# A change to a kernel

A Trainium2 kernel in raw Bass. Each change is traced through the code before it is run; then its result is given, and at the end why.

## The inputs

From the reference program:

~~~python
kernel_name = 'mk_conv_preact_d4_conv_nchw16_29c659'
~~~

The reference program's inputs, by name, type and shape:

~~~text
x: float32 [1, 16, 2048, 2048]
L0_conv_weights: float32 [15, 16, 16]
L0_conv_bias: float32 [15]
L1_conv_weights: float32 [15, 16, 16]
L1_conv_bias: float32 [15]
L2_conv_weights: float32 [15, 16, 16]
L2_conv_bias: float32 [15]
L3_conv_weights: float32 [15, 16, 16]
L3_conv_bias: float32 [15]
~~~

## The kernel

This version passes the check below. Parts that the changes do not touch are left out, as marked.

~~~python
from contextlib import ExitStack
import numpy as np
import concourse.bass as bass
from concourse import mybir
LAYERS = 4
CH = 16
BLK = 128
PAIR = 2 * CH
SUB = 4
RANGE = 64
WROWS = 2
WIDE = PAIR * WROWS
COLS = BLK // WIDE
CHUNKS = RANGE // WROWS
REGIONS = CHUNKS // COLS
BANK_REGIONS = 4
SUMS = 20
TWO = 2 * WIDE + 1
VW = CHUNKS // 2 * TWO
ROWS = 6 * CH
FEATS = 5 * CH
EPS = 1e-5
V_SLOTS = 4
U_, V_, E_, B_, P_, Q_ = (slice(CH * k, CH * k + CH) for k in range(6))
(D_DIA, D_GAM, D_TRACE, D_RHO, D_TOTAL, R_DIA, SWAP, R_GAM, SAME, S_DIA, S_GAM, ALL_TRACE, R_RHO, S_RHO,
 ALL_TOTAL) = range(15)
def pair_tiles(n):
    return [(r, J) for r in range(n // RANGE) for J in range(r * RANGE // BLK, n // BLK)]
def strips(n):
    groups = n // SUB
    out = [[(0, 0, 0, n)]]
    for q in range(1, groups // 2):
        out.append([(0, q, SUB * q, n - SUB * q), (n - SUB * q, groups - q, n - SUB * q, SUB * q)])
    return out + [[(0, groups // 2, n // 2, n // 2)]]
def lay_out(x):
    n = x.shape[2]
    x = x[0]
    xt = np.ascontiguousarray(x.transpose(0, 2, 1))
    tiles = pair_tiles(n)
    v = np.zeros((len(tiles), BLK, CHUNKS // 2, TWO), np.float32)
    v[:, :, :, WIDE] = 1.0
    row, col = np.arange(RANGE)[:, None], np.arange(BLK)[None]
    for t, (r, J) in enumerate(tiles):
        rows, cols = slice(r * RANGE, (r + 1) * RANGE), slice(J * BLK, (J + 1) * BLK)
        for h, a in enumerate((x, xt)):
            blk = a[:, rows, cols]
            if r * RANGE // BLK == J:
                i, j = row + r * RANGE, col + J * BLK
                blk = np.where((i <= j if h == 0 else i < j)[None], blk, np.float32(0))
            blk = blk.reshape(CH, CHUNKS // 2, 2, WROWS, BLK).transpose(4, 1, 2, 0, 3)
            for k in range(2):
                at = k * (WIDE + 1) + h * CH * WROWS
                v[t, :, :, at:at + CH * WROWS] = blk[:, :, k].reshape(BLK, CHUNKS // 2, CH * WROWS)
    z = np.zeros((len(strips(n)), 2, CH, SUB, n), np.float32)
    for q, strip in enumerate(strips(n)):
        for at, g, j, width in strip:
# ... lines 57 to 59 left out
def as_units(z):
    count, _, n = z.shape
    twos = z[:count - 1].reshape(count // 2, 2, BLK, n).transpose(0, 2, 1, 3)
    return np.ascontiguousarray(twos).reshape(count // 2, BLK, 2 * n), np.ascontiguousarray(z[count - 1, :, 0:n // 2])
# ... lines 64 to 72 left out
        for at, g, j, width in strip:
# ... lines 74 to 79 left out
def constants(n):
    eye = np.eye
    part = np.arange(BLK)
    half, chan_of, sub_of = part // (CH * SUB), part // SUB % CH, part % SUB
    v_half, v_chan = part % WIDE // (CH * WROWS), part // WROWS % CH
    v_sub = part // WIDE * WROWS + part % WROWS
    sign = np.where(half == 0, 1., -1.)
    v_sign = np.where(v_half == 0, 1., -1.)
    r, o = np.arange(ROWS)[:, None], np.arange(ROWS)[None]
# ... lines 89 to 92 left out
    own_chan = (chan_of[:, None] == np.arange(CH)).astype(np.float64)
    def gram_place(first, weight):
        m = np.zeros((BLK, FEATS))
        m[:, first:first + CH] = (v_chan[:, None] == np.arange(CH)) * weight[:, None] / (2. * n * n)
        return m
    def channel_spread(first, weight):
        m = np.zeros((FEATS, BLK))
        m[first:first + CH] = own_chan.T * weight / 2
        return m
# ... lines 102 to 126 left out
    where, at = {}, 0
# ... lines 128 to 133 left out
def build(nc, n, v, twos, half, dia, dia_pair, weights, biases, const_f32, twos_out, half_out, out_dia, where):
    F32 = mybir.dt.float32
    ALU, ACT, AX = mybir.AluOpType, mybir.ActivationFunctionType, mybir.AxisListType
    nb = n // BLK
    nr = n // RANGE
    groups = n // SUB
    per_block = BLK // SUB
    tiles = pair_tiles(n)
    last_of_range = {r: t for t, (r, J) in enumerate(tiles)}
    todo = strips(n)
    half_strip = len(todo) - 1
    units = [(2 * d, 2 * d + 1) for d in range(half_strip // 2)]
    units.insert(4, (half_strip,))
    order = [(u, k, q) for u, unit in enumerate(units) for k, q in enumerate(unit)]
    BANK = min(512, n)
# ... lines 149 to 151 left out
    with ctx:
        def sb(name, shape, dt=F32):
            return ctx.enter_context(nc.sbuf_tensor(name, shape, dt))
        def sem(name):
            return ctx.enter_context(nc.semaphore(name))
        Z_OWN = 17
        early = sb("early", [BLK, V_SLOTS * VW])
        ring_own = sb("ring_own", [BLK, Z_OWN, n])
        vbuf = early[:, :].rearrange("p (s w) -> p s w", s=V_SLOTS)
# ... lines 161 to 163 left out
        after = min(V_SLOTS * VW // n, 8) // 2
        reuse = after - 1
        TWOS = own_twos + after
# ... lines 167 to 169 left out
        def home(u):
            if units[u] == (half_strip,):
                return half_buf, TWOS, 0
            d = units[u][0] // 2
            return two_buf[d % TWOS], d % TWOS, d // TWOS
        def strip_buf(u, k):
            return home(u)[0] if units[u] == (half_strip,) else home(u)[0][:, k * n:(k + 1) * n]
        const = sb("const", [BLK, const_f32.shape[1]])
        col_sum = sb("col_sum", [BLK, nb, PAIR])
        part_sum = sb("part_sum", [BLK, SUMS, PAIR])
        row_sum = sb("row_sum", [BLK, groups])
        row_term = row_sum
        stage_buf = sb("stage", [BLK, max(2 * REGIONS * WIDE, n, nb * FEATS + SUB * BLK)])
        stage = stage_buf[:, 0:2 * REGIONS * WIDE].rearrange("p (s m w) -> p s m w", s=2, m=REGIONS)
        f1s = stage_buf[:, 0:nb * FEATS].rearrange("p (b f) -> p b f", f=FEATS)
        coef_s = stage_buf[0:FEATS, nb * FEATS:nb * FEATS + SUB * BLK].rearrange("f (a m) -> f a m", a=SUB)
        col_term = stage_buf[:, 0:n]
        gram_all = sb("gram_all", [BLK, REGIONS, max(WIDE, 48)])
# ... lines 188 to 193 left out
        bias_sb = sb("bias_sb", [1, LAYERS, 15])
        beta = sb("beta", [1, LAYERS])
        step_m = sb("step_m", [97, LAYERS, ROWS])
        step_mean = sb("step_mean", [97, LAYERS, ROWS])
# ... lines 198 to 215 left out
        wsize = LAYERS * 6 * ROWS
        place_size = 2 * wsize + 4 * LAYERS * CH
        early_size = place_size + LAYERS * 15 * CH + 2 * nb * FEATS + LAYERS * ROWS
        early_slots = -(-early_size // n)
        early_use = ring_own[:, Z_OWN - early_slots:, :].rearrange("p s w -> p (s w)")
        place_buf = early_use[0:CH, 0:place_size]
        at = place_size + LAYERS * 15 * CH
        wt = early_use[0:CH, place_size:at].rearrange("p (l k o) -> p l k o", l=LAYERS, k=15)
        dia2 = early_use[:, at:at + nb * FEATS].rearrange("p (b f) -> p b f", f=FEATS)
        dia2s = early_use[:, at + nb * FEATS:at + 2 * nb * FEATS].rearrange("p (b f) -> p b f", f=FEATS)
        brow = early_use[0:1, at + 2 * nb * FEATS:early_size].rearrange("p (l r) -> p l r", l=LAYERS)
        place = [place_buf[:, m * wsize:(m + 1) * wsize].rearrange("p (l r o) -> p l r o", l=LAYERS, r=6)
                 for m in range(2)]
        wtmp = place_buf[:, 2 * wsize:place_size].rearrange("p (k l o) -> p k l o", k=4, l=LAYERS)
        ps = ctx.enter_context(nc.psum_tensor("ps", [BLK, 8, 512], F32))
        def regions(r):
            half = ps[:, r % 2 * 4:r % 2 * 4 + 4, 0:BANK_REGIONS * (WIDE + 2)]
            return half.rearrange("p b (m w) -> p b m w", m=BANK_REGIONS)
        dia_acc = ps[0:FEATS, 0, 512 - FEATS:512]
        def c(name):
            rows, at, width = where[name]
            return const[0:rows, at:at + width]
        ident, sub = c("ident"), c("sub")
        def by_channel(s):
            slot = vbuf[:, s]
            return bass.AP(slot.tensor, slot.offset, [list(slot.ap[0]), [WROWS, PAIR], [TWO, CHUNKS // 2],
                                                      [WIDE + 1, 2], [1, WROWS]])
        v_in = [sem(f"v_in{s}") for s in range(V_SLOTS)]
        z_in = [sem(f"z_in{s}") for s in range(TWOS + 1)]
        z_out = [sem(f"z_out{s}") for s in range(TWOS + 1)]
        const_in, dia_loaded, weights_in = sem("const_in"), sem("dia_loaded"), sem("weights_in")
        dia_scaled, dia_multiplied, dia_cov_done = sem("dia_scaled"), sem("dia_multiplied"), sem("dia_cov_done")
        gram_done, summed, sum_added = sem("gram_done"), sem("summed"), sem("sum_added")
        gram_staged, sums_taken, gram_added = sem("gram_staged"), sem("sums_taken"), sem("gram_added")
        place_done, matrices_in, beta_done = sem("place_done"), sem("matrices_in"), sem("beta_done")
        pool_own, dve_own = sem("pool_own"), sem("dve_own")
        to_pe, from_pe = sem("to_pe"), sem("from_pe")
# ... lines 253 to 258 left out
        def _(sp):
            def load(u):
                buf, s, _ = home(u)
                sp.dma_start(buf, half if s == TWOS else twos[units[u][0] // 2]).then_inc(z_in[s], 16)
            for t in range(len(tiles)):
                if t >= V_SLOTS:
                    sp.wait_ge(gram_done, t - V_SLOTS + 1)
                    sp.wait_ge(summed, t - V_SLOTS + 1)
                sp.dma_start(vbuf[:, t % V_SLOTS], v[t]).then_inc(v_in[t % V_SLOTS], 16)
                if t == V_SLOTS - 1:
                    for layer in range(LAYERS):
                        sp.dma_start(wt[:, layer], weights[layer].rearrange("k c o -> c k o")).then_inc(weights_in, 16)
                        sp.dma_start(bias_sb[:, layer],
                                     biases[layer].rearrange("(z k) -> z k", z=1)).then_inc(weights_in, 16)
                    sp.dma_start(const[:, :], const_f32).then_inc(const_in, 16)
                    sp.dma_start(dia2[:, :, :], dia_pair).then_inc(dia_loaded, 16)
                    sp.dma_start(dia_in[:, :, :], dia).then_inc(dia_loaded, 16)
                if t == len(tiles) // 2:
                    sp.wait_ge(place_done, 1)
                    for m, dst in enumerate((step_m, step_mean)):
                        for rb in range(6):
                            sp.dma_start(dst[rb * CH:(rb + 1) * CH], place[m][:, :, rb, :]).then_inc(matrices_in, 16)
                    sp.wait_ge(beta_done, 1)
                    sp.dma_start(step_mean[96:97], brow[:, :, :]).then_inc(matrices_in, 16)
            sp.wait_ge(matrices_in, 16 * 13)
            sp.wait_ge(dia_cov_done, 1)
            for u in range(own_twos + 1):
                load(u)
            sp.wait_ge(gram_done, len(tiles))
            sp.wait_ge(summed, len(tiles))
            for u in range(own_twos + 1, len(units)):
                _, s, turn = home(u)
                if turn == 0 and s >= own_twos + reuse:
                    sp.wait_ge(col_term_done, 1)
                    sp.wait_ge(row_term_done, 1)
                    sp.wait_ge(dia_ready, 1)
                if turn:
                    sp.wait_ge(z_out[s], 16 * turn)
                load(u)
            for s in range(TWOS):
                sp.wait_ge(z_out[s], 16 * len(range(s, half_strip // 2, TWOS)))
            sp.wait_ge(z_out[TWOS], 16)
            sp.wait_ge(dia_out, 16 * 4)
        @block.gpsimd
        def _(pool):
            own = [0]
            def link(ins):
                own[0] += 1
                ins.then_inc(pool_own, 1)
                pool.wait_ge(pool_own, own[0])
            def add_gram(r):
                pool.wait_ge(gram_staged, r + 1)
                if r:
                    pool.wait_ge(gram_added, r)
                nc.gpsimd.tensor_tensor(gram_all[:, :, 0:WIDE], gram_all[:, :, 0:WIDE], stage[:, r % 2],
                                        ALU.add).then_inc(gram_added, 1)
            link(nc.gpsimd.memset(gram_all[:, :, :], 0.0))
            link(nc.gpsimd.memset(col_sum[:, :, :], 0.0))
            pool.wait_ge(weights_in, 16 * 2 * LAYERS)
            coefs, mean_coefs = place
            def w(k):
                return wt[:, :, k, :]
            def put(dst, a, b, op=ALU.add):
                link(nc.gpsimd.tensor_tensor(dst, a, b, op))
            def neg(dst, a):
                link(nc.gpsimd.tensor_scalar(dst, a, -1.0, None, ALU.mult))
            link(nc.gpsimd.memset(coefs, 0.0))
            link(nc.gpsimd.memset(mean_coefs, 0.0))
            UR, VR, ER, BR, PR, QR = range(6)
# ... lines 328 to 355 left out
            mb = mean_coefs
            def more(rb, cols, a, op=ALU.add):
                put(mb[:, :, rb, cols], mb[:, :, rb, cols], a, op)
            for rb, r, s_ in ((UR, R_RHO, S_RHO), (VR, R_GAM, S_GAM), (ER, R_DIA, S_DIA)):
# ... lines 360 to 374 left out
            own[0] += 1
            nc.gpsimd.tensor_tensor(mb[:, :, BR, E_], mb[:, :, BR, E_], td, ALU.subtract).then_inc(pool_own, 1)
            pool.wait_ge(pool_own, own[0])
            nc.gpsimd.memset(col[:, 7:8], 0.0).then_inc(place_done, 1)
            for t, (r, J) in enumerate(tiles):
                pool.wait_ge(summed, t + 1)
                if t:
                    pool.wait_ge(sum_added, t)
                nc.gpsimd.tensor_tensor(col_sum[:, J], col_sum[:, J], part_sum[:, t % SUMS], ALU.add).then_inc(sum_added, 1)
                if last_of_range[r] == t and r:
                    add_gram(r - 1)
            add_gram(nr - 1)
        @block.scalar
        def _(act):
            for r in range(nr):
                act.wait_ge(gram_done, last_of_range[r] + 1)
                if r >= 2:
                    act.wait_ge(gram_added, r - 1)
                nc.scalar.activation(stage[:, r % 2].rearrange("p (b m) w -> p b m w", m=BANK_REGIONS),
                                     regions(r)[:, :, :, 1:1 + WIDE], ACT.Copy).then_inc(gram_staged, 1)
                for k in range(COLS):
                    lanes = slice(k * WIDE, (k + 1) * WIDE)
                    at = 0 if k % 2 else WIDE + 1
                    last = nc.scalar.activation(
                        row_sum[lanes, r * REGIONS:(r + 1) * REGIONS].rearrange("p (b m) -> p b m", m=BANK_REGIONS),
                        regions(r)[lanes, :, :, at], ACT.Copy)
                last.then_inc(sums_taken, 1)
                if r == 1:
                    act.wait_ge(dia_multiplied, 1)
                    nc.scalar.activation(dia_cov[:, :], dia_acc, ACT.Copy).then_inc(dia_cov_done, 1)
            def root(layer):
                act.wait_ge(root_in, layer + 1)
                nc.scalar.activation(col[:, 4:5], col[:, 3:4], ACT.Sqrt).then_inc(root_out, 1)
            root(0)
            act.wait_ge(f2_ready, 1)
            for b in range(banks):
                last = nc.scalar.activation(f2[:, b * BANK:(b + 1) * BANK], ps[0:FEATS, 4 + b, 0:BANK], ACT.Copy)
            last.then_inc(f2_done, 1)
            for layer in range(1, LAYERS):
                root(layer)
            act.wait_ge(terms_ready, 2)
            nc.scalar.activation(col_term[:, :].rearrange("p (b w) -> p b w", b=banks),
                                 ps[:, 4:4 + banks, 0:BANK], ACT.Copy).then_inc(col_term_done, 1)
            for p, (u, k, q) in enumerate(order):
                buf, s, _ = home(u)
                if k == len(units[u]) - 1:
                    act.wait_ge(finished, p + 1)
                    act.dma_start(half_out if s == TWOS else twos_out[units[u][0] // 2], buf).then_inc(z_out[s], 16)
                if q == half_strip:
                    act.wait_ge(dia_taken, 1)
                    for m in range(4):
                        act.dma_start(out_dia[m], dia_sb[32 * m:32 * m + CH, :]).then_inc(dia_out, 16)
        @block.vector
        def _(dve):
            own = [0]
            def link(ins):
                own[0] += 1
                ins.then_inc(dve_own, 1)
                dve.wait_ge(dve_own, own[0])
            tt = nc.vector.tensor_tensor
            for t in range(len(tiles)):
                s = t % V_SLOTS
                dve.wait_ge(v_in[s], 16 * (t // V_SLOTS + 1))
                if t >= SUMS:
                    dve.wait_ge(sum_added, t - SUMS + 1)
                nc.vector.tensor_reduce(part_sum[:, t % SUMS], by_channel(s), AX.XYZ, ALU.add).then_inc(summed, 1)
                if t == 4:
                    dve.wait_ge(const_in, 16)
                    dve.wait_ge(dia_loaded, 32)
                    tt(dia2s[:, :, :], dia2[:, :, :], c("dia_scale").unsqueeze(1).to_broadcast([BLK, nb, FEATS]),
                       ALU.mult).then_inc(dia_scaled, 1)
                if t == 8:
                    dve.wait_ge(weights_in, 16 * 2 * LAYERS)
                    link(nc.vector.tensor_reduce(beta[:, :], bias_sb[:, :, :], AX.X, ALU.add))
                    link(nc.vector.memset(brow[:, :, :], 0.0))
                    nc.vector.tensor_copy(brow[:, :, 0:4 * CH],
                                          beta[:, :].unsqueeze(2).to_broadcast([1, LAYERS, 4 * CH])).then_inc(beta_done, 1)
                    link(nc.vector.memset(rs[:, :, :], 0.0))
                    link(nc.vector.memset(normed[:, :], 0.0))
                    nc.vector.memset(normed[96:97, FEATS:FEATS + 1], 1.0)
                    nc.vector.memset(m80[:, :, :], 0.0)
                    link(nc.vector.memset(mean_row[:, :], 0.0))
            dve.wait_ge(sum_added, len(tiles))
            dve.wait_ge(gram_done, len(tiles))
            dve.wait_ge(sums_taken, nr)
            dve.wait_ge(matrices_in, 16 * 13)
            tt(spread, row_sum[:, :].unsqueeze(2).to_broadcast([BLK, groups, SUB]),
               c("v_sub").unsqueeze(1).to_broadcast([BLK, groups, SUB]), ALU.mult).then_inc(to_pe, 1)
            nc.vector.tensor_copy(f1[:, :, 2 * CH:3 * CH], dia_in[:, :, :])
            dve.wait_ge(gram_added, nr)
            link(nc.vector.tensor_reduce(gram[:, :], gram_all[:, :, 0:WIDE].rearrange("p m w -> p w m"), AX.X, ALU.add))
            g3 = gram[:, :].rearrange("p (c a) -> p c a", a=WROWS)
            nc.vector.memset(ones, 1.0)
# ... lines 468 to 471 left out
            tt(rs[:, 1, 4 * CH:], gram_own[:, 0:CH], gram_own[:, CH:], ALU.subtract)
            dve.wait_ge(from_pe, 1)
            by_row = ps[:, 0, 0:nb * PAIR].rearrange("p (b c) -> p b c", c=PAIR)
            tt(f1[:, :, 0:CH], col_sum[:, :, CH:], by_row[:, :, 0:CH], ALU.add)
            link(tt(f1[:, :, CH:2 * CH], col_sum[:, :, 0:CH], by_row[:, :, CH:], ALU.add))
            nc.vector.tensor_scalar(f1[:, :, 0:2 * CH], f1[:, :, 0:2 * CH], 1.0 / n, None, ALU.mult).then_inc(to_pe, 1)
            dve.wait_ge(to_pe, 2)
            dve.wait_ge(from_pe, 2)
            link(nc.vector.tensor_copy(means[:, :], ps[:, 2, 0:3 * CH]))
            for k in range(2):
# ... lines 482 to 493 left out
            link(nc.vector.tensor_copy(state_t[:, :], c("state_t")))
            dve.wait_ge(from_pe, 3)
            link(nc.vector.tensor_copy(state[:, FEATS:], ps[0:ROWS, 0, 0:1]))
            link(nc.vector.tensor_copy(m_col[:, :], ps[0:FEATS, 0, 1:2]))
            dve.wait_ge(dia_cov_done, 1)
            link(tt(phi[:, :], ps[0:FEATS, 3, 0:FEATS], dia_cov[:, :], ALU.add))
            tt(phi[:, :], phi[:, :], c("blocks"), ALU.mult).then_inc(to_pe, 1)
            pe_in, pe_out = 4, 3
            for layer in range(LAYERS):
                dve.wait_ge(from_pe, pe_out + 1)
                link(tt(col[:, 0:1], state[:, FEATS:], ps[0:ROWS, 0, 0:1], ALU.subtract))
                link(tt(col[:, 1:2], col[:, 0:1], col[:, 0:1], ALU.mult))
                link(tt(prod[:, :], state[:, 0:FEATS], ps[0:ROWS, 1, 0:FEATS], ALU.mult))
                nc.vector.tensor_reduce(col[:, 2:3], prod[:, :], AX.X, ALU.add).then_inc(to_pe, 1)
                dve.wait_ge(from_pe, pe_out + 2)
                nc.vector.tensor_scalar(col[:, 3:4], ps[0:ROWS, 2, 0:1], EPS, None, ALU.add).then_inc(root_in, 1)
                dve.wait_ge(root_out, layer + 1)
                link(nc.vector.reciprocal(col[:, 5:6], col[:, 4:5]))
                link(tt(col[:, 2:3], col[:, 5:6], col[:, 5:6], ALU.mult))
# ... lines 513 to 516 left out
                tt(normed[0:ROWS, FEATS:], col[:, 0:1], col[:, 5:6], ALU.mult).then_inc(to_pe, 1)
                dve.wait_ge(from_pe, pe_out + 3)
                tt(state[:, :], state[:, :], ps[0:ROWS, 3, 0:FEATS + 1], ALU.add)
                tt(mean_row[:, :], mean_row[:, :], ps[0:1, 2, 256:256 + ROWS], ALU.add)
                tt(state_t[:, :], state_t[:, :], ps[0:FEATS, 0, 256:256 + ROWS], ALU.add).then_inc(to_pe, 1)
                pe_in, pe_out = pe_in + 3, pe_out + 3
            dve.wait_ge(to_pe, pe_in)
            tt(coef[:, 2], state_t[:, V_], state_t[:, P_], ALU.subtract)
            link(tt(coef[:, 3], state_t[:, U_], state_t[:, P_], ALU.subtract))
# ... lines 526 to 528 left out
            for h in range(2):
                nc.vector.tensor_copy(by_half[:, h], coef[:, h].unsqueeze(2).to_broadcast([FEATS, CH, SUB]))
                for a in range(SUB):
                    tt(coef_s[:, a].rearrange("f (h c a) -> f h c a", h=2, a=SUB)[:, h],
                       coef[:, 1 - h].unsqueeze(2).to_broadcast([FEATS, CH, SUB]),
                       c("own_sub")[0:FEATS, a * SUB:(a + 1) * SUB].unsqueeze(1).to_broadcast([FEATS, CH, SUB]), ALU.mult)
            dve.wait_ge(from_pe, pe_out + 1)
            link(tt(krow[:, :], mean_row[:, U_], ps[0:1, 2, 0:CH], ALU.subtract))
            nc.vector.tensor_copy(k_col[:, 0], krow[:, :].unsqueeze(2).to_broadcast([1, CH, SUB]))
            nc.vector.tensor_copy(k_row[:, 1], krow[:, :].unsqueeze(2).to_broadcast([1, CH, SUB]))
            tt(mixer[:, :, :], ps[:, 0, 0:PAIR].unsqueeze(2).to_broadcast([BLK, PAIR, SUB]),
               sub.unsqueeze(1).to_broadcast([BLK, PAIR, SUB]), ALU.mult).then_inc(to_pe, 1)
            dve.wait_ge(terms_ready, 1)
            nc.vector.tensor_copy(row_term[:, :], ps[:, 3, 0:groups]).then_inc(row_term_done, 1)
            dve.wait_ge(row_term_done, 1)
            dve.wait_ge(col_term_done, 1)
            for p, (u, k, q) in enumerate(order):
                buf, first = strip_buf(u, k), 4 * (p % 2)
                acc = ps[:, first:first + banks, 0:BANK]
                dve.wait_ge(mixed, p + 1)
                for at, g, j, width in todo[q]:
                    done = 0
# ... lines 551 to 568 left out
                if q == half_strip:
                    dve.wait_ge(dia_ready, 1)
                    for m in range(4):
                        last = nc.vector.tensor_copy(dia_sb[32 * m:32 * m + CH, :],
                                                     ps[32 * m:32 * m + CH, first + 3, 0:quarter])
                    last.then_inc(dia_taken, 1)
        @block.tensor
        def _(pe):
            mm = nc.tensor.matmul
            for t, (r, J) in enumerate(tiles):
                s = t % V_SLOTS
                opens = t == 0 or tiles[t - 1][0] != r
                closes = last_of_range[r] == t
                if opens and r >= 2:
                    pe.wait_ge(gram_staged, r - 1)
                    pe.wait_ge(sums_taken, r - 1)
                if opens and r == 2:
                    pe.wait_ge(dia_scaled, 1)
                    for b in range(nb):
                        last = mm(dia_acc, dia2s[:, b], dia2[:, b], start=b == 0, stop=b == nb - 1)
                    last.then_inc(dia_multiplied, 1)
                    pe.wait_ge(dia_cov_done, 1)
                pe.wait_ge(v_in[s], 16 * (t // V_SLOTS + 1))
                for k in range(CHUNKS):
                    m, lane, odd = k // COLS, k % COLS * WIDE, k % 2
                    at = k // 2 * TWO + odd * (WIDE + 1)
                    last = mm(regions(r)[lane:lane + WIDE, m // BANK_REGIONS, m % BANK_REGIONS, 1 - odd:WIDE + 2 - odd],
                              vbuf[:, s, at:at + WIDE], vbuf[:, s, at - odd:at - odd + WIDE + 1],
                              start=opens and m % BANK_REGIONS == 0, stop=closes and m % BANK_REGIONS == BANK_REGIONS - 1)
                last.then_inc(gram_done, 1)
            one = ones[:, 0:1]
            pe.wait_ge(sums_taken, nr)
            pe.wait_ge(to_pe, 1)
            for b in range(nb):
                last = mm(ps[:, 0, b * PAIR:(b + 1) * PAIR],
                          spread[:, b * per_block:(b + 1) * per_block].rearrange("p g a -> p (g a)"),
                          c("pair"), start=True, stop=True)
            last.then_inc(from_pe, 1)
            pe.wait_ge(to_pe, 2)
            for b in range(nb):
                last = mm(ps[:, 2, 0:3 * CH], c("mean"), f1[:, b, 0:3 * CH], start=b == 0, stop=b == nb - 1)
            last.then_inc(from_pe, 1)
            pe.wait_ge(to_pe, 3)
            mm(ps[0:ROWS, 0, 0:1], mean_row[:, :], one, start=True, stop=True)
            mm(ps[0:FEATS, 0, 1:2], m80[:, 0], one, start=True, stop=True)
# ... lines 614 to 619 left out
            for b in range(nb):
                last = nc.tensor.transpose(ps[0:FEATS, 4 + b * BLK // BANK, b * BLK % BANK:b * BLK % BANK + BLK],
                                           f1[:, b], ident)
            last.then_inc(f2_ready, 1)
            pe_in = 4
            for layer in range(LAYERS):
                pe.wait_ge(to_pe, pe_in)
                mm(ps[0:ROWS, 0, 0:1], c("centre"), state[:, FEATS:], start=True, stop=True)
                mm(ps[0:ROWS, 1, 0:FEATS], state_t[:, :], phi[:, :], start=True, stop=True).then_inc(from_pe, 1)
                pe.wait_ge(to_pe, pe_in + 1)
                mm(ps[0:ROWS, 2, 0:1], c("energy"), col[:, 2:3], start=True, stop=False)
                mm(ps[0:ROWS, 2, 0:1], c("energy_mean"), col[:, 1:2], start=False, stop=True).then_inc(from_pe, 1)
                pe.wait_ge(to_pe, pe_in + 2)
                mm(ps[0:ROWS, 3, 0:FEATS], step_m[0:ROWS, layer], normed[0:ROWS, 0:FEATS], start=True, stop=True)
                mm(ps[0:ROWS, 3, FEATS:FEATS + 1], step_mean[:, layer], normed[:, FEATS:], start=True, stop=True)
# ... lines 635 to 637 left out
                pe_in += 3
            pe.wait_ge(to_pe, pe_in)
            mm(ps[:, 0, 0:CH], c("spread_p"), state_t[:, P_], start=True, stop=False)
            mm(ps[:, 0, 0:CH], c("spread_q"), state_t[:, Q_], start=False, stop=True)
            mm(ps[:, 0, CH:PAIR], c("spread_p"), state_t[:, P_], start=True, stop=False)
            mm(ps[:, 0, CH:PAIR], c("spread_nq"), state_t[:, Q_], start=False, stop=True)
            mm(ps[0:1, 2, 0:CH], m_col[:, :], state_t[:, P_], start=True, stop=True).then_inc(from_pe, 1)
            pe.wait_ge(to_pe, pe_in + 1)
            pe.wait_ge(f2_done, 1)
            by_sub = f2.rearrange("f (g a) -> f g a", a=SUB)
            for a in range(SUB):
# ... lines 649 to 651 left out
            for b in range(banks):
                mm(ps[:, 4 + b, 0:BANK], coef_t[:, :, :].rearrange("f c a -> f (c a)"), f2[:, b * BANK:(b + 1) * BANK],
                   start=True, stop=False)
                last = mm(ps[:, 4 + b, 0:BANK], k_col[:, :, :, :].rearrange("z h c a -> z (h c a)"), ones[:, 0:BANK],
                          start=False, stop=True)
            last.then_inc(terms_ready, 1)
            for p, (u, k, q) in enumerate(order):
                buf, first = strip_buf(u, k), 4 * (p % 2)
                _, s, turn = home(u)
                width = sum(s_[3] for s_ in todo[q])
                if p == 0:
                    pe.wait_ge(row_term_done, 1)
                elif p == 1:
                    pe.wait_ge(col_term_done, 1)
                else:
                    pe.wait_ge(finished, p - 1)
# ... lines 668 to 681 left out
def kernel(x, **inputs):
# ... lines 683 to 686 left out
    def dram(name, a):
        arrays[name] = a
        aps[name] = nc.dram_tensor(name, a.shape, mybir.dt.from_np(a.dtype), kind="ExternalInput").ap()
        return aps[name]
    x = np.asarray(x)
    n = x.shape[2]
    nb = n // BLK
# ... lines 694 to 701 left out
    half = dram("half_in", half_in)
# ... lines 703 to 707 left out
    twos_out = nc.dram_tensor("out", twos_in.shape, mybir.dt.float32, kind="ExternalOutput").ap()
    half_out = nc.dram_tensor("half_out", half_in.shape, mybir.dt.float32, kind="ExternalOutput").ap()
    out_dia = nc.dram_tensor("out_dia", (4, CH, n // 4), mybir.dt.float32, kind="ExternalOutput").ap()
# ... lines 711 to 714 left out
~~~

## The check

Each version is built for the chip and then run in the instruction-level simulator with its race detector on. The run must end, and the outputs must be finite and agree with the reference within bounds. A version can fail by a data race, a semaphore race, a deadlock, NaN or inf, wrong values, a read of memory that it has not written, or a refusal by the build. The simulator fills memory that was never written with NaN and refuses most reads of bytes that still belong to an earlier tile.

## Change 1, to the kernel above

~~~diff
--- before.py
+++ after.py
@@ -14,18 +14,28 @@
 CHUNKS = RANGE // WROWS
 REGIONS = CHUNKS // COLS
 BANK_REGIONS = 4
-SUMS = 20
-TWO = 2 * WIDE + 1
-VW = CHUNKS // 2 * TWO
+MARKS = 2
+FOUR = PAIR * SUB + MARKS * COLS
+VW = RANGE // SUB * FOUR
+QUAD = 4
+V_SLOTS = 2 * QUAD
 ROWS = 6 * CH
 FEATS = 5 * CH
 EPS = 1e-5
-V_SLOTS = 4
 U_, V_, E_, B_, P_, Q_ = (slice(CH * k, CH * k + CH) for k in range(6))
 (D_DIA, D_GAM, D_TRACE, D_RHO, D_TOTAL, R_DIA, SWAP, R_GAM, SAME, S_DIA, S_GAM, ALL_TRACE, R_RHO, S_RHO,
  ALL_TOTAL) = range(15)
 def pair_tiles(n):
-    return [(r, J) for r in range(n // RANGE) for J in range(r * RANGE // BLK, n // BLK)]
+    nb = n // BLK
+    out = []
+    for J in range(nb // 2 + 1):
+        for e in range(2):
+            for first in (J, nb - J) if 0 < J < nb // 2 else (J,):
+                out += [(2 * first + e, k) for k in range(first, nb)]
+    return out
+def quads(n):
+    tiles = pair_tiles(n)
+    return [list(dict.fromkeys(r for r, _ in tiles[t:t + QUAD])) for t in range(0, len(tiles), QUAD)]
 def strips(n):
     groups = n // SUB
     out = [[(0, 0, 0, n)]]
@@ -37,20 +47,19 @@
     x = x[0]
     xt = np.ascontiguousarray(x.transpose(0, 2, 1))
     tiles = pair_tiles(n)
-    v = np.zeros((len(tiles), BLK, CHUNKS // 2, TWO), np.float32)
-    v[:, :, :, WIDE] = 1.0
+    v = np.zeros((len(tiles), BLK, RANGE // SUB, FOUR), np.float32)
     row, col = np.arange(RANGE)[:, None], np.arange(BLK)[None]
     for t, (r, J) in enumerate(tiles):
+        at = PAIR * SUB + COLS * quads(n)[t // QUAD].index(r)
+        v[t, :, :, at:at + COLS] = 1.0
         rows, cols = slice(r * RANGE, (r + 1) * RANGE), slice(J * BLK, (J + 1) * BLK)
         for h, a in enumerate((x, xt)):
             blk = a[:, rows, cols]
             if r * RANGE // BLK == J:
                 i, j = row + r * RANGE, col + J * BLK
                 blk = np.where((i <= j if h == 0 else i < j)[None], blk, np.float32(0))
-            blk = blk.reshape(CH, CHUNKS // 2, 2, WROWS, BLK).transpose(4, 1, 2, 0, 3)
-            for k in range(2):
-                at = k * (WIDE + 1) + h * CH * WROWS
-                v[t, :, :, at:at + CH * WROWS] = blk[:, :, k].reshape(BLK, CHUNKS // 2, CH * WROWS)
+            blk = blk.reshape(CH, RANGE // SUB, SUB, BLK).transpose(3, 1, 0, 2)
+            v[t, :, :, h * CH * SUB:(h + 1) * CH * SUB] = blk.reshape(BLK, RANGE // SUB, CH * SUB)
     z = np.zeros((len(strips(n)), 2, CH, SUB, n), np.float32)
     for q, strip in enumerate(strips(n)):
         for at, g, j, width in strip:
@@ -82,7 +91,7 @@
     part = np.arange(BLK)
     half, chan_of, sub_of = part // (CH * SUB), part // SUB % CH, part % SUB
     v_half, v_chan = part % WIDE // (CH * WROWS), part // WROWS % CH
-    v_sub = part // WIDE * WROWS + part % WROWS
+    v_sub = part % WROWS * COLS + part // WIDE
     sign = np.where(half == 0, 1., -1.)
     v_sign = np.where(v_half == 0, 1., -1.)
     r, o = np.arange(ROWS)[:, None], np.arange(ROWS)[None]
@@ -135,11 +144,11 @@
     F32 = mybir.dt.float32
     ALU, ACT, AX = mybir.AluOpType, mybir.ActivationFunctionType, mybir.AxisListType
     nb = n // BLK
-    nr = n // RANGE
+    sums = n // 2 // PAIR
     groups = n // SUB
     per_block = BLK // SUB
     tiles = pair_tiles(n)
-    last_of_range = {r: t for t, (r, J) in enumerate(tiles)}
+    spans = quads(n)
     todo = strips(n)
     half_strip = len(todo) - 1
     units = [(2 * d, 2 * d + 1) for d in range(half_strip // 2)]
@@ -154,7 +163,7 @@
             return ctx.enter_context(nc.sbuf_tensor(name, shape, dt))
         def sem(name):
             return ctx.enter_context(nc.semaphore(name))
-        Z_OWN = 17
+        Z_OWN = 13
         early = sb("early", [BLK, V_SLOTS * VW])
         ring_own = sb("ring_own", [BLK, Z_OWN, n])
         vbuf = early[:, :].rearrange("p (s w) -> p s w", s=V_SLOTS)
@@ -176,11 +185,10 @@
             return home(u)[0] if units[u] == (half_strip,) else home(u)[0][:, k * n:(k + 1) * n]
         const = sb("const", [BLK, const_f32.shape[1]])
         col_sum = sb("col_sum", [BLK, nb, PAIR])
-        part_sum = sb("part_sum", [BLK, SUMS, PAIR])
         row_sum = sb("row_sum", [BLK, groups])
         row_term = row_sum
-        stage_buf = sb("stage", [BLK, max(2 * REGIONS * WIDE, n, nb * FEATS + SUB * BLK)])
-        stage = stage_buf[:, 0:2 * REGIONS * WIDE].rearrange("p (s m w) -> p s m w", s=2, m=REGIONS)
+        stage_buf = sb("stage", [BLK, max(2 * REGIONS * (WIDE + MARKS), n, nb * FEATS + SUB * BLK)])
+        stage = stage_buf[:, 0:2 * REGIONS * (WIDE + MARKS)].rearrange("p (s m w) -> p s m w", s=2, m=REGIONS)
         f1s = stage_buf[:, 0:nb * FEATS].rearrange("p (b f) -> p b f", f=FEATS)
         coef_s = stage_buf[0:FEATS, nb * FEATS:nb * FEATS + SUB * BLK].rearrange("f (a m) -> f a m", a=SUB)
         col_term = stage_buf[:, 0:n]
@@ -216,8 +224,9 @@
         wsize = LAYERS * 6 * ROWS
         place_size = 2 * wsize + 4 * LAYERS * CH
         early_size = place_size + LAYERS * 15 * CH + 2 * nb * FEATS + LAYERS * ROWS
-        early_slots = -(-early_size // n)
+        early_slots = -(-(early_size + sums * PAIR) // n)
         early_use = ring_own[:, Z_OWN - early_slots:, :].rearrange("p s w -> p (s w)")
+        part_sum = ring_own[:, Z_OWN - 1, n // 2:n // 2 + sums * PAIR].rearrange("p (s c) -> p s c", c=PAIR)
         place_buf = early_use[0:CH, 0:place_size]
         at = place_size + LAYERS * 15 * CH
         wt = early_use[0:CH, place_size:at].rearrange("p (l k o) -> p l k o", l=LAYERS, k=15)
@@ -228,25 +237,24 @@
                  for m in range(2)]
         wtmp = place_buf[:, 2 * wsize:place_size].rearrange("p (k l o) -> p k l o", k=4, l=LAYERS)
         ps = ctx.enter_context(nc.psum_tensor("ps", [BLK, 8, 512], F32))
-        def regions(r):
-            half = ps[:, r % 2 * 4:r % 2 * 4 + 4, 0:BANK_REGIONS * (WIDE + 2)]
+        def regions(q):
+            half = ps[:, q % 2 * 4:q % 2 * 4 + 4, 0:BANK_REGIONS * (WIDE + MARKS)]
             return half.rearrange("p b (m w) -> p b m w", m=BANK_REGIONS)
         dia_acc = ps[0:FEATS, 0, 512 - FEATS:512]
         def c(name):
             rows, at, width = where[name]
             return const[0:rows, at:at + width]
         ident, sub = c("ident"), c("sub")
-        def by_channel(s):
-            slot = vbuf[:, s]
-            return bass.AP(slot.tensor, slot.offset, [list(slot.ap[0]), [WROWS, PAIR], [TWO, CHUNKS // 2],
-                                                      [WIDE + 1, 2], [1, WROWS]])
+        def chunk(s, k, width):
+            rows = vbuf[:, s].rearrange("p (q e b) -> p q e b", q=RANGE // SUB, b=COLS)
+            return rows[:, k // COLS, 0:width, k % COLS]
         v_in = [sem(f"v_in{s}") for s in range(V_SLOTS)]
         z_in = [sem(f"z_in{s}") for s in range(TWOS + 1)]
         z_out = [sem(f"z_out{s}") for s in range(TWOS + 1)]
         const_in, dia_loaded, weights_in = sem("const_in"), sem("dia_loaded"), sem("weights_in")
         dia_scaled, dia_multiplied, dia_cov_done = sem("dia_scaled"), sem("dia_multiplied"), sem("dia_cov_done")
         gram_done, summed, sum_added = sem("gram_done"), sem("summed"), sem("sum_added")
-        gram_staged, sums_taken, gram_added = sem("gram_staged"), sem("sums_taken"), sem("gram_added")
+        gram_staged, gram_added = sem("gram_staged"), sem("gram_added")
         place_done, matrices_in, beta_done = sem("place_done"), sem("matrices_in"), sem("beta_done")
         pool_own, dve_own = sem("pool_own"), sem("dve_own")
         to_pe, from_pe = sem("to_pe"), sem("from_pe")
@@ -260,26 +268,18 @@
             def load(u):
                 buf, s, _ = home(u)
                 sp.dma_start(buf, half if s == TWOS else twos[units[u][0] // 2]).then_inc(z_in[s], 16)
+            for layer in range(LAYERS):
+                sp.dma_start(wt[:, layer], weights[layer].rearrange("k c o -> c k o")).then_inc(weights_in, 16)
+                sp.dma_start(bias_sb[:, layer], biases[layer].rearrange("(z k) -> z k", z=1)).then_inc(weights_in, 16)
             for t in range(len(tiles)):
                 if t >= V_SLOTS:
                     sp.wait_ge(gram_done, t - V_SLOTS + 1)
                     sp.wait_ge(summed, t - V_SLOTS + 1)
                 sp.dma_start(vbuf[:, t % V_SLOTS], v[t]).then_inc(v_in[t % V_SLOTS], 16)
                 if t == V_SLOTS - 1:
-                    for layer in range(LAYERS):
-                        sp.dma_start(wt[:, layer], weights[layer].rearrange("k c o -> c k o")).then_inc(weights_in, 16)
-                        sp.dma_start(bias_sb[:, layer],
-                                     biases[layer].rearrange("(z k) -> z k", z=1)).then_inc(weights_in, 16)
                     sp.dma_start(const[:, :], const_f32).then_inc(const_in, 16)
                     sp.dma_start(dia2[:, :, :], dia_pair).then_inc(dia_loaded, 16)
                     sp.dma_start(dia_in[:, :, :], dia).then_inc(dia_loaded, 16)
-                if t == len(tiles) // 2:
-                    sp.wait_ge(place_done, 1)
-                    for m, dst in enumerate((step_m, step_mean)):
-                        for rb in range(6):
-                            sp.dma_start(dst[rb * CH:(rb + 1) * CH], place[m][:, :, rb, :]).then_inc(matrices_in, 16)
-                    sp.wait_ge(beta_done, 1)
-                    sp.dma_start(step_mean[96:97], brow[:, :, :]).then_inc(matrices_in, 16)
             sp.wait_ge(matrices_in, 16 * 13)
             sp.wait_ge(dia_cov_done, 1)
             for u in range(own_twos + 1):
@@ -306,14 +306,19 @@
                 own[0] += 1
                 ins.then_inc(pool_own, 1)
                 pool.wait_ge(pool_own, own[0])
-            def add_gram(r):
-                pool.wait_ge(gram_staged, r + 1)
-                if r:
-                    pool.wait_ge(gram_added, r)
-                nc.gpsimd.tensor_tensor(gram_all[:, :, 0:WIDE], gram_all[:, :, 0:WIDE], stage[:, r % 2],
-                                        ALU.add).then_inc(gram_added, 1)
+            def add_quad(q):
+                got = stage[:, q % 2]
+                pool.wait_ge(gram_staged, q + 1)
+                if q:
+                    pool.wait_ge(gram_added, q)
+                nc.gpsimd.tensor_tensor(gram_all[:, :, 0:WIDE], gram_all[:, :, 0:WIDE], got[:, :, 0:WIDE], ALU.add)
+                for k, r in enumerate(spans[q]):
+                    rows = row_sum[:, r * REGIONS:(r + 1) * REGIONS]
+                    last = nc.gpsimd.tensor_tensor(rows, rows, got[:, :, WIDE + k], ALU.add)
+                last.then_inc(gram_added, 1)
             link(nc.gpsimd.memset(gram_all[:, :, :], 0.0))
             link(nc.gpsimd.memset(col_sum[:, :, :], 0.0))
+            link(nc.gpsimd.memset(row_sum[:, :], 0.0))
             pool.wait_ge(weights_in, 16 * 2 * LAYERS)
             coefs, mean_coefs = place
             def w(k):
@@ -380,28 +385,30 @@
                 pool.wait_ge(summed, t + 1)
                 if t:
                     pool.wait_ge(sum_added, t)
-                nc.gpsimd.tensor_tensor(col_sum[:, J], col_sum[:, J], part_sum[:, t % SUMS], ALU.add).then_inc(sum_added, 1)
-                if last_of_range[r] == t and r:
-                    add_gram(r - 1)
-            add_gram(nr - 1)
+                nc.gpsimd.tensor_tensor(col_sum[:, J], col_sum[:, J], part_sum[:, t % sums], ALU.add).then_inc(sum_added, 1)
+                if t % QUAD == QUAD - 1 and t > QUAD:
+                    add_quad(t // QUAD - 1)
+            add_quad(len(spans) - 1)
         @block.scalar
         def _(act):
-            for r in range(nr):
-                act.wait_ge(gram_done, last_of_range[r] + 1)
-                if r >= 2:
-                    act.wait_ge(gram_added, r - 1)
-                nc.scalar.activation(stage[:, r % 2].rearrange("p (b m) w -> p b m w", m=BANK_REGIONS),
-                                     regions(r)[:, :, :, 1:1 + WIDE], ACT.Copy).then_inc(gram_staged, 1)
-                for k in range(COLS):
-                    lanes = slice(k * WIDE, (k + 1) * WIDE)
-                    at = 0 if k % 2 else WIDE + 1
-                    last = nc.scalar.activation(
-                        row_sum[lanes, r * REGIONS:(r + 1) * REGIONS].rearrange("p (b m) -> p b m", m=BANK_REGIONS),
-                        regions(r)[lanes, :, :, at], ACT.Copy)
-                last.then_inc(sums_taken, 1)
-                if r == 1:
+            for q in range(len(spans)):
+                act.wait_ge(gram_done, QUAD * (q + 1))
+                if q >= 2:
+                    act.wait_ge(gram_added, q - 1)
+                nc.scalar.activation(stage[:, q % 2].rearrange("p (b m) w -> p b m w", m=BANK_REGIONS),
+                                     regions(q), ACT.Copy).then_inc(gram_staged, 1)
+                if q == 1:
                     act.wait_ge(dia_multiplied, 1)
                     nc.scalar.activation(dia_cov[:, :], dia_acc, ACT.Copy).then_inc(dia_cov_done, 1)
+                if q == 5:
+                    act.wait_ge(place_done, 1)
+                if 5 <= q < 17:
+                    m, rb = divmod(q - 5, 6)
+                    dst = (step_m, step_mean)[m]
+                    act.dma_start(dst[rb * CH:(rb + 1) * CH], place[m][:, :, rb, :]).then_inc(matrices_in, 16)
+                if q == 17:
+                    act.wait_ge(beta_done, 1)
+                    act.dma_start(step_mean[96:97], brow[:, :, :]).then_inc(matrices_in, 16)
             def root(layer):
                 act.wait_ge(root_in, layer + 1)
                 nc.scalar.activation(col[:, 4:5], col[:, 3:4], ACT.Sqrt).then_inc(root_out, 1)
@@ -435,9 +442,12 @@
             for t in range(len(tiles)):
                 s = t % V_SLOTS
                 dve.wait_ge(v_in[s], 16 * (t // V_SLOTS + 1))
-                if t >= SUMS:
-                    dve.wait_ge(sum_added, t - SUMS + 1)
-                nc.vector.tensor_reduce(part_sum[:, t % SUMS], by_channel(s), AX.XYZ, ALU.add).then_inc(summed, 1)
+                if t >= sums:
+                    dve.wait_ge(sum_added, t - sums + 1)
+                nc.vector.tensor_reduce(
+                    part_sum[:, t % sums],
+                    vbuf[:, s].rearrange("p (q w) -> p q w", w=FOUR)[:, :, 0:PAIR * SUB].rearrange(
+                        "p q (c a) -> p c q a", a=SUB), AX.XY, ALU.add).then_inc(summed, 1)
                 if t == 4:
                     dve.wait_ge(const_in, 16)
                     dve.wait_ge(dia_loaded, 32)
@@ -456,12 +466,11 @@
                     link(nc.vector.memset(mean_row[:, :], 0.0))
             dve.wait_ge(sum_added, len(tiles))
             dve.wait_ge(gram_done, len(tiles))
-            dve.wait_ge(sums_taken, nr)
+            dve.wait_ge(gram_added, len(spans))
             dve.wait_ge(matrices_in, 16 * 13)
             tt(spread, row_sum[:, :].unsqueeze(2).to_broadcast([BLK, groups, SUB]),
                c("v_sub").unsqueeze(1).to_broadcast([BLK, groups, SUB]), ALU.mult).then_inc(to_pe, 1)
             nc.vector.tensor_copy(f1[:, :, 2 * CH:3 * CH], dia_in[:, :, :])
-            dve.wait_ge(gram_added, nr)
             link(nc.vector.tensor_reduce(gram[:, :], gram_all[:, :, 0:WIDE].rearrange("p m w -> p w m"), AX.X, ALU.add))
             g3 = gram[:, :].rearrange("p (c a) -> p c a", a=WROWS)
             nc.vector.memset(ones, 1.0)
@@ -575,29 +584,31 @@
         @block.tensor
         def _(pe):
             mm = nc.tensor.matmul
-            for t, (r, J) in enumerate(tiles):
-                s = t % V_SLOTS
-                opens = t == 0 or tiles[t - 1][0] != r
-                closes = last_of_range[r] == t
-                if opens and r >= 2:
-                    pe.wait_ge(gram_staged, r - 1)
-                    pe.wait_ge(sums_taken, r - 1)
-                if opens and r == 2:
-                    pe.wait_ge(dia_scaled, 1)
-                    for b in range(nb):
-                        last = mm(dia_acc, dia2s[:, b], dia2[:, b], start=b == 0, stop=b == nb - 1)
-                    last.then_inc(dia_multiplied, 1)
-                    pe.wait_ge(dia_cov_done, 1)
-                pe.wait_ge(v_in[s], 16 * (t // V_SLOTS + 1))
-                for k in range(CHUNKS):
-                    m, lane, odd = k // COLS, k % COLS * WIDE, k % 2
-                    at = k // 2 * TWO + odd * (WIDE + 1)
-                    last = mm(regions(r)[lane:lane + WIDE, m // BANK_REGIONS, m % BANK_REGIONS, 1 - odd:WIDE + 2 - odd],
-                              vbuf[:, s, at:at + WIDE], vbuf[:, s, at - odd:at - odd + WIDE + 1],
-                              start=opens and m % BANK_REGIONS == 0, stop=closes and m % BANK_REGIONS == BANK_REGIONS - 1)
-                last.then_inc(gram_done, 1)
+            def quad(parity, turn):
+                for slot in range(QUAD * parity, QUAD * parity + QUAD):
+                    opens, closes = slot % QUAD == 0, slot % QUAD == QUAD - 1
+                    pe.wait_ge(v_in[slot], 16 * (turn + 1))
+                    for k in range(CHUNKS):
+                        m, lane = k // COLS, k % COLS * WIDE
+                        last = mm(regions(parity)[lane:lane + WIDE, m // BANK_REGIONS, m % BANK_REGIONS],
+                                  chunk(slot, k, WIDE), chunk(slot, k, WIDE + MARKS),
+                                  start=opens and m % BANK_REGIONS == 0,
+                                  stop=closes and m % BANK_REGIONS == BANK_REGIONS - 1)
+                    last.then_inc(gram_done, 1)
+            quad(0, 0)
+            quad(1, 0)
+            pe.wait_ge(gram_staged, 1)
+            pe.wait_ge(dia_scaled, 1)
+            for b in range(nb):
+                last = mm(dia_acc, dia2s[:, b], dia2[:, b], start=b == 0, stop=b == nb - 1)
+            last.then_inc(dia_multiplied, 1)
+            with pe.Fori(1, len(spans) // 2) as turn:
+                pe.wait_ge(gram_staged, 2 * turn - 1)
+                quad(0, turn)
+                pe.wait_ge(gram_staged, 2 * turn)
+                quad(1, turn)
             one = ones[:, 0:1]
-            pe.wait_ge(sums_taken, nr)
+            pe.wait_ge(gram_staged, len(spans))
             pe.wait_ge(to_pe, 1)
             for b in range(nb):
                 last = mm(ps[:, 0, b * PAIR:(b + 1) * PAIR],
~~~

### Trace

1. The diff, hunk by hunk.
 - Constants: `FOUR` = 32·4+2·2 = 132, `VW` = 16·132 = 2112, `QUAD` = 4, `V_SLOTS` = 8. `pair_tiles` is reordered and `quads` is new.
 - `lay_out`: four rows per group, then mark columns of ones.
 - `constants`: `v_sub` becomes `part % 2 * 2 + part // 64`.
 - Buffers: `Z_OWN` 17 to 13, `part_sum` moves into `ring_own`, and `stage` widens to 66 columns.
 - `regions(q)` alternates per quad, `by_channel` goes, and `chunk` is new. `sums_taken` goes.
 - SP: weights load first, and the matrix DMAs leave SP.
 - Pool: `add_quad`, and a `row_sum` memset.
 - ACT: one copy per quad, and the 13 matrix DMAs from q=5.
 - DVE: new reduce operand, and waits on `gram_added`.
 - PE: `quad`, the diagonal matmuls after two quads, then `pe.Fori`.

2. Size. The code allows at most four output banks per strip, so n ≤ 2048. Both n = 1024 and n = 2048 fit the structure. At 2048 the trade of `early` against `ring_own` nearly balances: early grows (16896−8256)·4 = 34560 bytes and the ring shrinks 4·8192 = 32768. `part_sum` frees 2560 and `stage` adds 256, net −512 bytes. At 1024 growth is 8640−4096−640+64 = 3968 floats, 15872 bytes; the full total cannot be formed from the printed lines. The balanced case points to n = 2048, which is used below.

3. Tile order, nb = 16. J=0 gives r=0 with 16 tiles, then r=1 with 16. J=1, e=0 gives r=2 with 15 and r=30 with 1. J=8 gives r=16 and r=17 with 8 each. The sum is 272 tiles, 68 quads. Does a quad ever hold three ranges? Each pair of ranges fills exactly 16 tiles, so a quad holds at most two, which is `MARKS`.

4. Chunk layout. `"p (q e b)"` gives 16·66·2 = 2112. Element 2e+b for e<64 is channel e//2 and sub-row 2(e%2)+b. Partition 64b+e then has exactly the new `v_sub`. For e = 64 and 65 the elements are 128..131, which are the marks at `128 + 2*index`, both lanes. The other range's mark stays zero. Four regions of 66 columns are 264, below `dia_acc` at column 432. The values agree.

5. PSUM bits. k=0 opens bank 0 on partitions 0–63 and k=1 on 64–127; k=2 has m=1 and no start. Each bank and lane opens once per quad, so no open group is cleared.

6. `Fori(1, 34)`. Turn 1, parity 0 is q=2 and needs q=0 staged: `2*turn-1` = 1. Parity 1 is q=3 and needs q=1 staged: 2. Turn 33 uses q=66 and 67 with waits 65 and 66. `v_in[slot]` is awaited at 16·34 on the last trip, matching 272/8 = 34 loads. SP refills a slot only after `gram_done` and `summed` reach t−7. The counts close.

7. `part_sum`. `sums` = 32, so 1024 elements. `early_size` = 4864+960+2560+384 = 8768, and `early_slots` = ceil(9792/2048) = 5. `part_sum` sits at offsets 9216..10239 of `early_use`, beyond 8768. Could SP's early strip loads overwrite it? The half strip is only n/2 columns (`z[count - 1, :, 0:n // 2]`), and `part_sum` starts at column n/2 of the last slot. The definition of `half_buf` is left out; nothing printed puts a load in that half. DVE slot reuse at t=32 waits `sum_added` 1.

8. Pool. `row_sum` is zeroed under `link` before any add. The two range additions touch different columns, and the next quad waits `gram_added` q. The gram add has no increment of its own, but each Q7 core handles Pool instructions in its own order and the last one completes only when all eight have signalled. Stage operands are in SBUF, legal for Pool. `add_quad(0)` runs at t=7, `add_quad(66)` at t=271, then 67.

9. Progress. ACT at q=2 waits `gram_added` 1, which Pool gives at t=7 from `summed` 8. ACT at q=1 waits `dia_multiplied`; PE needs `dia_scaled`; DVE gives it at t=4 after loads SP issues at t=7, before any gate on slots. `place_done` needs only the weights, now first. `matrices_in` reaches 12+1 DMAs = 208 at q=17. No cycle appears.

10. DVE operand: partition plus c (32), q (16), a (4), with `AX.XY` reducing q and a into 32 sums. Final reads of `row_sum` and `gram_all` follow `gram_added` 68. The matrix DMAs wait for their producers on the issuing ACT queue. These close.

11. Removed waits on PE. `sums_taken` is covered, because staging now copies the marks too. The other removed line is `pe.wait_ge(dia_cov_done, 1)`. It followed the diagonal matmuls. Is another line now holding PE away from bank 0 while ACT reads `dia_acc`?
 - ACT at q=1 stages banks 4–7, increments `gram_staged` to 2, waits `dia_multiplied`, then reads `dia_acc = ps[0:FEATS, 0, 512 - FEATS:512]`, bank 0, partitions 0–79.
 - PE after `last.then_inc(dia_multiplied, 1)` enters turn 1: `pe.wait_ge(gram_staged, 1)` is already met before the diagonal matmuls. `quad(0, 1)` needs `v_in[0]` ≥ 32, which SP supplies after `gram_done` 1 and `summed` 1.
 - Its k=0 matmul writes `regions(0)[0:64, 0, 0]`, bank 0, partitions 0–63.
 Nothing in these waits mentions `dia_cov_done`, and even `gram_staged` 2 is raised before the read.

12. Are the bytes different enough to save it? PE writes columns 0–263 and ACT reads 432–511, and start clears bits, not data, so the numbers could survive in byte terms. The Trainium skill's PSUM page says that a TensorE write and a ScalarE read in one bank and quadrant at once collide even on disjoint columns, and that guards go by bank × quadrant. Quadrants 0 and 1 coincide, and k=1 adds quadrant 2.

13. Timing makes the overlap likely: both ACT's read and PE's next matmul are released by the end of the diagonal matmuls, with tile 8 normally loaded long before. SP's `dia_cov_done` wait comes only after all v loads, so it orders nothing here.

14. Weighing. Layout, counts, ring reuse and progress hold on the printed lines. The finding is an unordered ScalarE read and TensorE write of PSUM bank 0 after the dropped wait. It should be reported as a bank conflict before any wrong value could be. The remaining doubt is whether the checker reports conflicts over disjoint bytes.

Verdict before the run: it fails with a data race (chance of passing: 27 in 100).

### Result

The version failed with a data race.

~~~text
PsumBankConflict: PSUM bank conflict (core 0): Activation READ(ps) and the earlier PE WRITE(ps) both use PSUM bank 0, partitions 0-31, and nothing orders them: the earlier instruction is PE instruction #279 and engine Activation is only synchronized with PE instructions through #272.
Prior Instruction I-5304 :  PE Matmult out=[dt.float32@ps_set+198:[[4096, 64], [1, 66]]] in=[dt.float32@early_set+396:[[16896, 128], [2, 66]], dt.float32@early_set+396:[[16896, 128], [2, 64]]] start_tensor_calc=False stop_tensor_calc=False tile_size=(128, 64) tile_position=(0, 0) 
Current Instruction I-2364 : ACT Activation wait:S[dia_multiplied]>=1 out=[dt.float32@dia_cov_set:[[80, 80], [1, 80]]] in=[dt.float32@ps_set+432:[[4096, 80], [1, 80]], 0, 1, 0] func=ActivationFunctionType.Copy  update:S[dia_cov_done]++1
~~~

## Trying a fix

Step 11 found this fault. PE #272 is the last diagonal matmul (8·32+16), and #279 is k=6 of `quad(0, turn)`: `ps` offset 3·66 = 198, `early` offset 3·132 = 396. ACT reads `ps` 432 in the same bank. PE needs the dropped `dia_cov_done` wait.

~~~diff
--- before.py
+++ after.py
@@ -603,4 +603,5 @@
                 last = mm(dia_acc, dia2s[:, b], dia2[:, b], start=b == 0, stop=b == nb - 1)
             last.then_inc(dia_multiplied, 1)
+            pe.wait_ge(dia_cov_done, 1)
             with pe.Fori(1, len(spans) // 2) as turn:
                 pe.wait_ge(gram_staged, 2 * turn - 1)
~~~

The wait holds every later quad's bank 0 writes behind ACT's read. It closes no cycle: the read needs `gram_done` 8 and `dia_multiplied`, both already raised by PE before the wait. It stands outside the loop and changes no count or buffer. The remaining risk is a fault hidden by the early stop, in the loop's semaphore counts, the Pool additions or the left-out definition of `half_buf`. Chance of passing: 85 in 100.

The patched version passed the check.

The run confirms that ordering ACT's read before PE's next bank 0 write removes the conflict; the patched version was not run on a chip. The patch cures the fault. It gives up the overlap of that one read with the next quad's matmuls, an overlap that bank 0 does not allow. The rest of the change stays, and the printed lines show no other place to mend.

## Why change 1 failed

The deciding rule is on the Trainium skill's PSUM page: TensorE and ScalarE accesses must be ordered per bank and 32-partition quadrant, even on disjoint columns. Before the change, `pe.wait_ge(dia_cov_done, 1)` after the diagonal matmuls gave that order. A chip would be exposed too: the page reports a collision error, and mostly wrong data for the reader, when the accesses overlap. Whether they overlap there was not run.

The trace in hindsight. The verdict before the run was right. Step 11 decided it by asking what replaced the dropped wait, and step 12 by applying bank and quadrant instead of columns. The result settles step 14's doubt: the checker does report disjoint bytes of one bank. The message's count also confirms step 2's n = 2048, since 256 + nb gives nb = 16. Step 7 rested partly on the left-out definition of `half_buf`. The patched version passed with the `part_sum` placement unchanged, so the simulator found no fault there.

To carry over. When a change drops a wait, check that accesses by any two of TensorE, ScalarE and VectorE to the same PSUM bank and quadrant are still ordered, in either direction and reads included, even where the columns differ.
